# A change to a kernel

A Trainium2 kernel in raw Bass. Each change is traced through the code before it is run; then its result is given, and at the end why.

## The inputs

From the reference program:

~~~python
kernel_name = 'mk_adj_preln_d1_adj_r2_d83e45'
_drawn_inputs = setup_inputs
def setup_inputs(seed: int=0):
    np.random.seed(seed)
    _w = jnp.asarray
    def _rec_inputs():
        import jax
        import jax.numpy as jnp
        _gk = jax.random.key(seed)
        x = -0.0005207 + 1.001 * jax.random.normal(jax.random.fold_in(_gk, 1), (16, 512, 128), jnp.float32)
        _a = jax.random.bernoulli(jax.random.fold_in(_gk, 2), 0.015625, (16, 512, 512))
        _a = jnp.logical_or(_a, jnp.swapaxes(_a, -1, -2))
        _a = jnp.logical_or(_a, jnp.eye(512, dtype=bool))
        _af = _a.astype(jnp.float32)
        _af = _af * jax.random.uniform(jax.random.fold_in(_gk, 3), (16, 512, 512), jnp.float32, 0.05, 1)
        adj = _af
        return (x, adj)
    x, adj = _rec_inputs()
    def _L0_gnn_setup():
        import jax, jax.numpy as jnp
        import numpy as np
        B, N, F = (8, 512, 128)
        OUT, REL = (128, 16)
        NADJ = 7
        key = jax.random.key(seed)
        k0, k1, k2, k3, k4 = jax.random.split(key, 5)
        features = jax.random.normal(k0, (B, N, F), dtype=jnp.float32)
        A1 = jax.random.uniform(k1, (B, N, N), dtype=jnp.float32)
        A2 = jax.random.uniform(k2, (B, N, N), dtype=jnp.float32)
        W = jax.random.normal(k3, (NADJ, F + REL, OUT), dtype=jnp.float32) * 0.05
        W_edges = jnp.ones((NADJ, REL), dtype=jnp.float32)
        b = jax.random.uniform(k4, (N, OUT), dtype=jnp.float32, minval=-0.05, maxval=0.05)
        return {'features': features, 'A1': A1, 'A2': A2, 'W': W, 'W_edges': W_edges, 'b': b}
    _L0_gnn_all = _L0_gnn_setup()
    _L0_gnn_in = {k: v for k, v in _L0_gnn_all.items() if k in ('W', 'W_edges', 'b')}
    del _L0_gnn_all
    return {'x': x, 'adj': adj, 'L0_gnn_W': _L0_gnn_in['W'], 'L0_gnn_W_edges': _L0_gnn_in['W_edges'], 'L0_gnn_b': _L0_gnn_in['b']}
def setup_inputs(seed=0):
    import zlib
    import numpy as np
    out = dict(_drawn_inputs(seed))
    spreads = {'L0_gnn_W_edges': (1.0, 0.2)}
    factors = {'L0_gnn_b': 7.198}
    for name, (base, spread) in spreads.items():
        noise = np.random.default_rng([zlib.crc32(name.encode()), seed]).standard_normal(out[name].shape)
        drawn = base * np.exp(spread * noise) if base else spread * noise
        out[name] = jnp.asarray(drawn.astype(out[name].dtype))
    for name, factor in factors.items():
        out[name] = (out[name] * factor).astype(out[name].dtype)
    return out
~~~

## The kernel

This version passes the check below.

~~~python
from contextlib import ExitStack
import concourse.bass as bass
from concourse import mybir
ALU = mybir.AluOpType
ACT = mybir.ActivationFunctionType
F32 = mybir.dt.float32
F32R = mybir.dt.float32r
EPS = 1e-5
P = 128
H_RELS = (2, 5, 6)
AT_RELS = (3, 4)
A_RELS = (0, 1)
ORDER = H_RELS + AT_RELS + A_RELS
NPROD = len(ORDER)
NPB = 4
ORDER_A = A_RELS + AT_RELS
POOL_CHUNKS = 2
def gnn_kernel(nc: bass.Bass, x: bass.AP, xT: bass.AP, adj: bass.AP, adjT: bass.AP, W: bass.AP,
               W_edgesT: bass.AP, biasT: bass.AP, outT: bass.AP):
    B, N, F = x.shape
    R, FE, O = W.shape
    REL = FE - F
    C = N // P
    assert F == P and O == P and N == C * P and N <= 512 and R == NPROD and B % 2 == 0 and B >= 6
    x_dram = x.rearrange("b (c p) f -> b p c f", p=P)
    adj_dram = adj.rearrange("b (c p) m -> b p c m", p=P)
    adjT_dram = adjT.rearrange("b (c p) n -> b p c n", p=P)
    with ExitStack() as ctx:
        def sb(name, shape, dt=F32):
            return ctx.enter_context(nc.sbuf_tensor(name, shape, dt))
        def pair(name, shape, dt=F32):
            return [sb(f"{name}{i}", shape, dt) for i in range(2)]
        def bank(name):
            return ctx.enter_context(nc.psum_tensor(name, [P, 512], F32))
        def sem(name):
            return ctx.enter_context(nc.semaphore(name))
        x_sb = pair("x_sb", [P, C, F])
        xT_sb = pair("xT_sb", [P, N])
        adj_sb = pair("adj_sb", [P, C, N])
        adjT_sb = pair("adjT_sb", [P, C, N])
        norm = pair("norm", [P, C, F])
        h_hi = pair("h_hi", [P, C, F], F32R)
        h_lo = pair("h_lo", [P, C, F], F32R)
        hT_hi = pair("hT_hi", [P, N], F32R)
        hT_lo = pair("hT_lo", [P, N], F32R)
        a_hi = pair("a_hi", [P, C, N], F32R)
        a_lo = pair("a_lo", [P, C, N], F32R)
        aT_hi = pair("aT_hi", [P, C, N], F32R)
        aT_lo = pair("aT_lo", [P, C, N], F32R)
        x_bias = pair("x_bias", [P, N])
        sums = pair("sums", [P, 2, C])
        sum_parts = pair("sum_parts", [P, C, 2, 2, 2])
        sumsT = pair("sumsT", [8, N], F32R)
        best = pair("best", [P, N])
        o_sb = pair("o_sb", [P, N])
        stats = sb("stats", [P, C, 6])
        mean_var = sb("mean_var", [P, C, 2])
        var_eps = sb("var_eps", [P, C])
        std = sb("std", [P, C])
        rstd = sb("rstd", [P, C])
        wait_carrier = sb("wait_carrier", [P, 1])
        gT_hi = sb("gT_hi", [P, N], F32R)
        gT_lo = sb("gT_lo", [P, N], F32R)
        g_hi = sb("g_hi", [P, N], F32R)
        g_lo = sb("g_lo", [P, N], F32R)
        ident = sb("ident", [P, P])
        w_sb = sb("w_sb", [P, R, O])
        w_hi = sb("w_hi", [P, R, O], F32R)
        w_lo = sb("w_lo", [P, R, O], F32R)
        w_rel = sb("w_rel", [REL, R, O])
        w_edge = sb("w_edge", [REL, R])
        bias_sb = sb("bias_sb", [P, N])
        c_col = sb("c_col", [P, R])
        c_hi = sb("c_hi", [P, R], F32R)
        c_lo = sb("c_lo", [P, R])
        c_parts = sb("c_parts", [P, 4, 2, 2, 2])
        c_rows = sb("c_rows", [8, 4, O], F32R)
        bank_gT = bank("bank_gT")
        bank_g = bank("bank_g")
        bank_h = bank("bank_h")
        bank_s = bank("bank_s")
        bank_p = [bank(f"bank_p{i}") for i in range(NPB)]
        x_in = [sem(f"x_in{i}") for i in range(2)]
        xT_in = [sem(f"xT_in{i}") for i in range(2)]
        adj_in = [sem(f"adj_in{i}") for i in range(2)]
        adjT_in = [sem(f"adjT_in{i}") for i in range(2)]
        stored = [sem(f"stored{i}") for i in range(2)]
        adj0_in = [sem(f"adj0_in{c}") for c in range(C)]
        wrel_in = sem("wrel_in")
        w_in = sem("w_in")
        bias_in = sem("bias_in")
        ident_zeroed = sem("ident_zeroed")
        ident_ready = sem("ident_ready")
        w_hi_ready = sem("w_hi_ready")
        w_lo_ready = sem("w_lo_ready")
        c_psum = sem("c_psum")
        c_step = sem("c_step")
        crow_psum = sem("crow_psum")
        crow_ready = sem("crow_ready")
        stats_done = sem("stats_done")
        aggr_done = sem("aggr_done")
        vareps_ready = sem("vareps_ready")
        std_ready = sem("std_ready")
        rstd_ready = sem("rstd_ready")
        norm_ready = sem("norm_ready")
        hhi_ready = sem("hhi_ready")
        hlo_ready = sem("hlo_ready")
        xb_ready = sem("xb_ready")
        ahi_ready = sem("ahi_ready")
        alo_ready = sem("alo_ready")
        aThi_ready = sem("aThi_ready")
        aTlo_pool = sem("aTlo_pool")
        aTlo_dve = sem("aTlo_dve")
        hT_psum = sem("hT_psum")
        hThi_ready = sem("hThi_ready")
        hTlo_ready = sem("hTlo_ready")
        sumhi_ready = sem("sumhi_ready")
        sumlo_ready = sem("sumlo_ready")
        sumsT_psum = sem("sumsT_psum")
        sumsT_ready = sem("sumsT_ready")
        gT_psum = sem("gT_psum")
        gThi_ready = sem("gThi_ready")
        gTlo_ready = sem("gTlo_ready")
        g_psum = sem("g_psum")
        ghi_ready = sem("ghi_ready")
        glo_ready = sem("glo_ready")
        prod_psum = sem("prod_psum")
        best_begun = sem("best_begun")
        best_done = sem("best_done")
        out_ready = sem("out_ready")
        NBEST = NPROD - 1
        DVE_CHUNKS = C - POOL_CHUNKS
        FIRST, LAST = 2, B - 2
        def landed(b, q, skipped=0):
            return (b - q) * 8 + 16 * (1 - skipped)
        def pipeline(engine_type, step):
            for b in range(FIRST):
                step(b, b % 2, b == 0, False)
            with nc.Fori(FIRST // 2, LAST // 2, engines=[engine_type], hint_back_edge=True) as two:
                for q in range(2):
                    step(two * 2 + q, q, False, False)
            for b in range(LAST, B):
                step(b, b % 2, False, b == B - 1)
        block = ctx.enter_context(nc.Block())
        @block.sync
        def _(sp):
            def load(b, q):
                sp.wait_ge(norm_ready, b - 1)
                sp.dma_start(x_sb[q][:, :, :], x_dram[b]).then_inc(x_in[q], 16)
                sp.wait_ge(alo_ready, (b - 1) * C)
                sp.dma_start(adj_sb[q][:, :, :], adj_dram[b]).then_inc(adj_in[q], 16)
                sp.wait_ge(aTlo_pool, (b - 1) * POOL_CHUNKS)
                sp.wait_ge(aTlo_dve, (b - 1) * DVE_CHUNKS)
                sp.dma_start(adjT_sb[q][:, :, :], adjT_dram[b]).then_inc(adjT_in[q], 16)
                sp.wait_ge(xb_ready, b - 1)
                sp.dma_start(xT_sb[q][:, :], xT[b]).then_inc(xT_in[q], 16)
            def store(b, q):
                sp.wait_ge(out_ready, b + 1)
                sp.dma_start(outT[b], o_sb[q][:, :]).then_inc(stored[q], 16)
            def step(b, q, first, last):
                if not (isinstance(b, int) and b + 2 >= B):
                    load(b + 2, q)
                if not first:
                    store(b - 1, 1 - q)
            sp.dma_start(x_sb[0][:, :, :], x_dram[0]).then_inc(x_in[0], 16)
            for c in range(C):
                sp.dma_start(adj_sb[0][:, c, :], adj_dram[0][:, c, :]).then_inc(adj0_in[c], 16)
            sp.dma_start(w_sb[:, :, :], W[:, :F, :].rearrange("r f o -> f r o")).then_inc(w_in, 16)
            sp.dma_start(w_edge[:, :], W_edgesT).then_inc(wrel_in, 16)
            sp.dma_start(w_rel[:, :, :], W[:, F:, :].rearrange("r d o -> d r o")).then_inc(wrel_in, 16)
            sp.dma_start(adjT_sb[0][:, :, :], adjT_dram[0]).then_inc(adjT_in[0], 16)
            sp.dma_start(xT_sb[0][:, :], xT[0]).then_inc(xT_in[0], 16)
            sp.dma_start(bias_sb[:, :], biasT).then_inc(bias_in, 16)
            sp.dma_start(x_sb[1][:, :, :], x_dram[1]).then_inc(x_in[1], 16)
            sp.dma_start(adj_sb[1][:, :, :], adj_dram[1]).then_inc(adj_in[1], 16)
            sp.dma_start(adjT_sb[1][:, :, :], adjT_dram[1]).then_inc(adjT_in[1], 16)
            sp.dma_start(xT_sb[1][:, :], xT[1]).then_inc(xT_in[1], 16)
            pipeline(mybir.EngineType.SP, step)
            store(B - 1, (B - 1) % 2)
            for q in range(2):
                sp.wait_ge(stored[q], 16 * (B // 2))
        @block.gpsimd
        def _(pool):
            def split_adj_lo(b, q, again):
                if again:
                    pool.wait_ge(gT_psum, b - 1)
                for c in range(C):
                    pool.wait_ge(ahi_ready, b * C + c + 1)
                    nc.gpsimd.tensor_tensor(a_lo[q][:, c, :], adj_sb[q][:, c, :], a_hi[q][:, c, :].bitcast(F32),
                                            ALU.subtract).then_inc(alo_ready, 1)
            def split_adjT_lo(b, q, again):
                if again:
                    pool.wait_ge(g_psum, b - 1)
                for c in range(POOL_CHUNKS):
                    pool.wait_ge(aThi_ready, b * C + c + 1)
                    nc.gpsimd.tensor_tensor(aT_lo[q][:, c, :], adjT_sb[q][:, c, :], aT_hi[q][:, c, :].bitcast(F32),
                                            ALU.subtract).then_inc(aTlo_pool, 1)
            def add_bias(b, q, again):
                pool.wait_ge(xT_in[q], landed(b, q))
                if again:
                    pool.wait_ge(out_ready, b - 1)
                nc.gpsimd.tensor_tensor(x_bias[q][:, :], xT_sb[q][:, :], bias_sb[:, :], ALU.add).then_inc(xb_ready, 1)
            def finish(b, q, again):
                pool.wait_ge(xb_ready, b + 1)
                if again:
                    pool.wait_ge(stored[q], landed(b, q, 1))
                pool.wait_ge(best_done, (b + 1) * NBEST)
                nc.gpsimd.tensor_tensor(o_sb[q][:, :], best[q][:, :], x_bias[q][:, :], ALU.add).then_inc(out_ready, 1)
            def step(b, q, first, last):
                nb, nq, again = b + 1, 1 - q, not first
                if not first:
                    finish(b - 1, nq, not (isinstance(b, int) and b <= 2))
                if not last:
                    split_adj_lo(nb, nq, again)
                    add_bias(nb, nq, again)
                    split_adjT_lo(nb, nq, again)
            nc.gpsimd.memset(ident[:, :], 0.0).then_inc(ident_zeroed, 1)
            pool.wait_ge(ident_zeroed, 1)
            nc.gpsimd.affine_select(out=ident[:, :], in_=ident[:, :], compare_op=ALU.not_equal, fill=1.0,
                                    base=0, pattern=[[-1, P]], channel_multiplier=1).then_inc(ident_ready, 1)
            split_adj_lo(0, 0, False)
            split_adjT_lo(0, 0, False)
            pool.wait_ge(bias_in, 16)
            add_bias(0, 0, False)
            pipeline(mybir.EngineType.Pool, step)
            finish(B - 1, (B - 1) % 2, True)
        @block.scalar
        def _(act):
            def std_of(b):
                act.wait_ge(vareps_ready, b + 1)
                nc.scalar.activation(std[:, :], var_eps[:, :], ACT.Sqrt).then_inc(std_ready, 1)
            def split_adj(b, q, chunks, again):
                for c in chunks:
                    if isinstance(b, int) and b == 0:
                        act.wait_ge(adj0_in[c], 16)
                    elif c == 0:
                        act.wait_ge(adj_in[q], landed(b, q, 1 - q))
                    if again and c == 0:
                        act.wait_ge(gT_psum, b - 1)
                        act.wait_ge(sumlo_ready, b - 1)
                    nc.scalar.activation(a_hi[q][:, c, :], adj_sb[q][:, c, :], ACT.Copy,
                                         accum_out=sums[q][:, 0, c:c + 1]).then_inc(ahi_ready, 1)
            def split_adjT(b, q, again):
                act.wait_ge(adjT_in[q], landed(b, q))
                if again:
                    act.wait_ge(g_psum, b - 1)
                for c in range(C):
                    nc.scalar.activation(aT_hi[q][:, c, :], adjT_sb[q][:, c, :], ACT.Copy,
                                         accum_out=sums[q][:, 1, c:c + 1]).then_inc(aThi_ready, 1)
            def split_h(b, q, again):
                act.wait_ge(norm_ready, b + 1)
                if again:
                    act.wait_ge(g_psum, b - 1)
                nc.scalar.activation(h_hi[q][:, :, :], norm[q][:, :, :], ACT.Relu).then_inc(hhi_ready, 1)
            def split_hT(b, q, again):
                act.wait_ge(hT_psum, b + 1)
                if again:
                    act.wait_ge(prod_psum, (b - 2) * NPROD + len(H_RELS))
                nc.scalar.activation(hT_hi[q][:, :], bank_h[:, 0:N], ACT.Relu).then_inc(hThi_ready, 1)
            def split_gT(b, first):
                act.wait_ge(gT_psum, b + 1)
                if not first:
                    act.wait_ge(prod_psum, b * NPROD - len(A_RELS))
                nc.scalar.activation(gT_hi[:, :], bank_gT[:, 0:N], ACT.Copy).then_inc(gThi_ready, 1)
            def split_g(b, first):
                act.wait_ge(g_psum, b + 1)
                if not first:
                    act.wait_ge(prod_psum, b * NPROD)
                nc.scalar.activation(g_hi[:, :], bank_g[:, 0:N], ACT.Copy).then_inc(ghi_ready, 1)
            def begin_best(b, q, again):
                r = ORDER[0]
                act.wait_ge(prod_psum, b * NPROD + 1)
                if again:
                    act.wait_ge(out_ready, b - 1)
                nc.scalar.activation(best[q][:, :], bank_p[0][:, 0:N], ACT.Identity,
                                     bias=c_col[:, r:r + 1]).then_inc(best_begun, 1)
            def copy_sumsT(b, q, again):
                act.wait_ge(sumsT_psum, b + 1)
                if again:
                    act.wait_ge(prod_psum, (b - 1) * NPROD)
                nc.scalar.activation(sumsT[q][:, :], bank_s[0:8, 0:N], ACT.Copy).then_inc(sumsT_ready, 1)
            def step(b, q, first, last):
                nb, nq, again = b + 1, 1 - q, not first
                if not last:
                    split_adj(nb, nq, range(0, 3), again)
                    std_of(nb)
                split_gT(b, first)
                if not last:
                    split_h(nb, nq, again)
                    split_adj(nb, nq, range(3, C), again)
                begin_best(b, q, not (isinstance(b, int) and b < 2))
                if not last:
                    split_adjT(nb, nq, again)
                split_g(b, first)
                if first:
                    copy_sumsT(0, 0, False)
                if not last:
                    split_hT(nb, nq, again)
                    copy_sumsT(nb, nq, again)
            std_of(0)
            split_adj(0, 0, range(0, 2), False)
            split_h(0, 0, False)
            split_adj(0, 0, range(2, C), False)
            act.wait_ge(w_in, 16)
            nc.scalar.activation(w_hi[:, :, :], w_sb[:, :, :], ACT.Copy).then_inc(w_hi_ready, 1)
            split_hT(0, 0, False)
            split_adjT(0, 0, False)
            act.wait_ge(c_step, 1)
            pipeline(mybir.EngineType.Activation, step)
        @block.vector
        def _(dve):
            def layernorm(b, q, again):
                dve.wait_ge(x_in[q], landed(b, q))
                for c in range(C):
                    last = nc.vector.bn_stats(stats[:, c, :], x_sb[q][:, c, :])
                last.then_inc(stats_done, 1)
                dve.wait_ge(stats_done, b + 1)
                nc.vector.memset(wait_carrier[:, :], 0.0)
                for c in range(C):
                    last = nc.vector.bn_aggr(mean_var[:, c, :], stats[:, c, :])
                last.then_inc(aggr_done, 1)
                dve.wait_ge(aggr_done, b + 1)
                nc.vector.tensor_scalar(var_eps[:, :], mean_var[:, :, 1], EPS, None, ALU.add).then_inc(vareps_ready, 1)
                dve.wait_ge(std_ready, b + 1)
                nc.vector.reciprocal(rstd[:, :], std[:, :]).then_inc(rstd_ready, 1)
                dve.wait_ge(rstd_ready, b + 1)
                if again:
                    dve.wait_ge(hT_psum, b - 1)
                    dve.wait_ge(hhi_ready, b - 1)
                for c in range(C):
                    last = nc.vector.tensor_scalar(norm[q][:, c, :], x_sb[q][:, c, :], mean_var[:, c, 0:1],
                                                   rstd[:, c:c + 1], ALU.subtract, ALU.mult)
                last.then_inc(norm_ready, 1)
            def split_h_lo(b, q):
                dve.wait_ge(hhi_ready, b + 1)
                nc.vector.scalar_tensor_tensor(out=h_lo[q][:, :, :], in0=norm[q][:, :, :], scalar=0.0,
                                               in1=h_hi[q][:, :, :].bitcast(F32), op0=ALU.max,
                                               op1=ALU.subtract).then_inc(hlo_ready, 1)
            def split_hT_lo(b, q):
                dve.wait_ge(hThi_ready, b + 1)
                nc.vector.scalar_tensor_tensor(out=hT_lo[q][:, :], in0=bank_h[:, 0:N], scalar=0.0,
                                               in1=hT_hi[q][:, :].bitcast(F32), op0=ALU.max,
                                               op1=ALU.subtract).then_inc(hTlo_ready, 1)
            def split_adjT_lo(b, q):
                for c in range(POOL_CHUNKS, C):
                    dve.wait_ge(aThi_ready, b * C + c + 1)
                    nc.vector.tensor_tensor(aT_lo[q][:, c, :], adjT_sb[q][:, c, :], aT_hi[q][:, c, :].bitcast(F32),
                                            ALU.subtract).then_inc(aTlo_dve, 1)
            def split_gT_lo(b):
                dve.wait_ge(gThi_ready, b + 1)
                nc.vector.tensor_tensor(gT_lo[:, :], bank_gT[:, 0:N], gT_hi[:, :].bitcast(F32),
                                        ALU.subtract).then_inc(gTlo_ready, 1)
            def split_g_lo(b):
                dve.wait_ge(ghi_ready, b + 1)
                nc.vector.tensor_tensor(g_lo[:, :], bank_g[:, 0:N], g_hi[:, :].bitcast(F32),
                                        ALU.subtract).then_inc(glo_ready, 1)
            def split_sums(b, q, again):
                dve.wait_ge(ahi_ready, (b + 1) * C)
                dve.wait_ge(aThi_ready, (b + 1) * C)
                if again:
                    dve.wait_ge(sumsT_psum, b - 1)
                parts = sum_parts[q]
                s = sums[q][:, :, :].rearrange("p d c -> p c d")
                for copy in range(2):
                    last = nc.vector.tensor_copy(parts[:, :, copy, :, 0].bitcast(F32R), s)
                last.then_inc(sumhi_ready, 1)
                dve.wait_ge(sumhi_ready, b + 1)
                for copy in range(2):
                    last = nc.vector.tensor_tensor(parts[:, :, copy, :, 1], s, parts[:, :, copy, :, 0],
                                                   ALU.subtract)
                last.then_inc(sumlo_ready, 1)
            def take_best(b, q, i):
                r = ORDER[i]
                if i == 1:
                    dve.wait_ge(best_begun, b + 1)
                else:
                    dve.wait_ge(best_done, b * NBEST + i - 1)
                dve.wait_ge(prod_psum, b * NPROD + i + 1)
                if r in H_RELS:
                    op = nc.vector.scalar_tensor_tensor(out=best[q][:, :], in0=bank_p[i % NPB][:, 0:N],
                                                        scalar=c_col[:, r:r + 1], in1=best[q][:, :],
                                                        op0=ALU.add, op1=ALU.max)
                else:
                    op = nc.vector.tensor_tensor(best[q][:, :], bank_p[i % NPB][:, 0:N], best[q][:, :], ALU.max)
                op.then_inc(best_done, 1)
            def step(b, q, first, last):
                nb, nq, again = b + 1, 1 - q, not first
                if not last:
                    layernorm(nb, nq, again)
                split_gT_lo(b)
                if not last:
                    split_h_lo(nb, nq)
                take_best(b, q, 1)
                take_best(b, q, 2)
                if not last:
                    split_adjT_lo(nb, nq)
                    split_sums(nb, nq, again)
                split_g_lo(b)
                if not last:
                    split_hT_lo(nb, nq)
                for i in range(3, NPROD):
                    take_best(b, q, i)
            layernorm(0, 0, False)
            split_h_lo(0, 0)
            nc.vector.memset(c_parts[:, :, :, :, :], 0.0)
            dve.wait_ge(c_psum, 1)
            nc.vector.tensor_copy(c_col[:, :], bank_g[:, 0:R]).then_inc(c_step, 1)
            dve.wait_ge(c_step, 1)
            nc.vector.tensor_copy(c_hi[:, :], c_col[:, :]).then_inc(c_step, 1)
            dve.wait_ge(c_step, 2)
            nc.vector.tensor_tensor(c_lo[:, :], c_col[:, :], c_hi[:, :].bitcast(F32), ALU.subtract).then_inc(c_step, 1)
            dve.wait_ge(c_step, 3)
            for d, rels in enumerate((A_RELS, AT_RELS)):
                for copy, part in enumerate((c_hi[:, :].bitcast(F32), c_lo[:, :])):
                    for s in range(2):
                        last = nc.vector.tensor_copy(c_parts[:, 2 * d:2 * d + 2, copy, d, s],
                                                     part[:, rels[0]:rels[0] + 2])
            last.then_inc(c_step, 1)
            dve.wait_ge(w_hi_ready, 1)
            nc.vector.tensor_tensor(w_lo[:, :, :], w_sb[:, :, :], w_hi[:, :, :].bitcast(F32),
                                    ALU.subtract).then_inc(w_lo_ready, 1)
            split_hT_lo(0, 0)
            dve.wait_ge(crow_psum, 1)
            nc.vector.tensor_copy(c_rows[:, :, :], bank_g[0:8, :].rearrange("k (r o) -> k r o", r=4)
                                  ).then_inc(crow_ready, 1)
            split_adjT_lo(0, 0)
            split_sums(0, 0, False)
            pipeline(mybir.EngineType.DVE, step)
        @block.tensor
        def _(pe):
            def transpose_h(b, q, first):
                pe.wait_ge(norm_ready, b + 1)
                if not first:
                    pe.wait_ge(hTlo_ready, b)
                for c in range(C):
                    last = nc.tensor.transpose(bank_h[:, c * P:(c + 1) * P], norm[q][:, c, :], ident[:, :])
                last.then_inc(hT_psum, 1)
            def transpose_sums(b, q, first):
                if not first:
                    pe.wait_ge(sumsT_ready, b)
                pe.wait_ge(sumlo_ready, b + 1)
                for c in range(C):
                    last = nc.tensor.transpose(bank_s[0:8, c * P:(c + 1) * P],
                                               sum_parts[q][:, c, :, :, :].rearrange("p a b c -> p (a b c)"),
                                               ident[:, :])
                last.then_inc(sumsT_psum, 1)
            def aggregate_T(b, q, first):
                pe.wait_ge(hlo_ready, b + 1)
                if not first:
                    pe.wait_ge(gTlo_ready, b)
                for c in range(C):
                    pe.wait_ge(ahi_ready, b * C + c + 1)
                    nc.tensor.matmul(bank_gT[:, 0:N], h_hi[q][:, c, :], a_hi[q][:, c, :], start=(c == 0), stop=False)
                    nc.tensor.matmul(bank_gT[:, 0:N], h_lo[q][:, c, :], a_hi[q][:, c, :], start=False, stop=False)
                for c in range(C):
                    pe.wait_ge(alo_ready, b * C + c + 1)
                    last = nc.tensor.matmul(bank_gT[:, 0:N], h_hi[q][:, c, :], a_lo[q][:, c, :],
                                            start=False, stop=(c == C - 1))
                last.then_inc(gT_psum, 1)
            def aggregate(b, q, first):
                if not first:
                    pe.wait_ge(glo_ready, b)
                for c in range(C):
                    pe.wait_ge(aThi_ready, b * C + c + 1)
                    nc.tensor.matmul(bank_g[:, 0:N], h_hi[q][:, c, :], aT_hi[q][:, c, :], start=(c == 0), stop=False)
                    nc.tensor.matmul(bank_g[:, 0:N], h_lo[q][:, c, :], aT_hi[q][:, c, :], start=False, stop=False)
                for c in range(C):
                    if c < POOL_CHUNKS:
                        pe.wait_ge(aTlo_pool, b * POOL_CHUNKS + c + 1)
                    else:
                        pe.wait_ge(aTlo_dve, b * DVE_CHUNKS + c - POOL_CHUNKS + 1)
                    last = nc.tensor.matmul(bank_g[:, 0:N], h_hi[q][:, c, :], aT_lo[q][:, c, :],
                                            start=False, stop=(c == C - 1))
                last.then_inc(g_psum, 1)
            def product(b, q, i, first):
                r = ORDER[i]
                dst = bank_p[i % NPB][:, 0:N]
                if i == NPB:
                    pe.wait_ge(best_begun, b + 1)
                elif i > NPB:
                    pe.wait_ge(best_done, b * NBEST + i - NPB)
                elif not first:
                    pe.wait_ge(best_done, b * NBEST)
                if r in H_RELS:
                    pe.wait_ge(hTlo_ready, b + 1)
                    hi, lo = hT_hi[q], hT_lo[q]
                elif r in AT_RELS:
                    pe.wait_ge(gTlo_ready, b + 1)
                    hi, lo = gT_hi, gT_lo
                else:
                    pe.wait_ge(glo_ready, b + 1)
                    hi, lo = g_hi, g_lo
                nc.tensor.matmul(dst, w_hi[:, r, :], hi[:, :], start=True, stop=False)
                nc.tensor.matmul(dst, w_lo[:, r, :], hi[:, :], start=False, stop=False)
                last = nc.tensor.matmul(dst, w_hi[:, r, :], lo[:, :], start=False, stop=(r in H_RELS))
                if r not in H_RELS:
                    pe.wait_ge(sumsT_ready, b + 1)
                    last = nc.tensor.matmul(dst, c_rows[:, ORDER_A.index(r), :], sumsT[q][:, :],
                                            start=False, stop=True)
                last.then_inc(prod_psum, 1)
            def step(b, q, first, last):
                nb, nq = b + 1, 1 - q
                aggregate_T(b, q, first)
                if first:
                    pe.wait_ge(w_lo_ready, 1)
                for i in range(3):
                    product(b, q, i, first)
                aggregate(b, q, first)
                if first:
                    transpose_sums(0, 0, True)
                if not last:
                    transpose_h(nb, nq, False)
                product(b, q, 3, first)
                product(b, q, 4, first)
                if not last:
                    transpose_sums(nb, nq, False)
                product(b, q, 5, first)
                product(b, q, 6, first)
            pe.wait_ge(ident_ready, 1)
            transpose_h(0, 0, True)
            pe.wait_ge(wrel_in, 32)
            for r in range(R):
                last = nc.tensor.matmul(bank_g[:, r:r + 1], w_rel[:, r, :], w_edge[:, r:r + 1], start=True, stop=True)
            last.then_inc(c_psum, 1)
            pe.wait_ge(c_step, 4)
            for k in range(4):
                last = nc.tensor.transpose(bank_g[0:8, k * P:(k + 1) * P],
                                           c_parts[:, k, :, :, :].rearrange("p a b c -> p (a b c)"), ident[:, :])
            last.then_inc(crow_psum, 1)
            pe.wait_ge(crow_ready, 1)
            pipeline(mybir.EngineType.PE, step)
def kernel(x, adj, L0_gnn_W, L0_gnn_W_edges, L0_gnn_b):
    import numpy as np
    import concourse.bacc as bacc
    from concourse.bass_utils import run_bass_kernel_spmd
    batch, nodes, features = x.shape
    given = {
        "x": np.ascontiguousarray(x),
        "xT": np.ascontiguousarray(np.transpose(x, (0, 2, 1))),
        "adj": np.ascontiguousarray(adj),
        "adjT": np.ascontiguousarray(np.transpose(adj, (0, 2, 1))),
        "W": np.ascontiguousarray(L0_gnn_W),
        "W_edgesT": np.ascontiguousarray(np.transpose(L0_gnn_W_edges)),
        "biasT": np.ascontiguousarray(np.transpose(L0_gnn_b)),
    }
    nc = bacc.Bacc("TRN2", target_bir_lowering=False, num_devices=1)
    arrays, args = {}, []
    for name, a in given.items():
        arrays[f"in_{name}_dram"] = a
        args.append(nc.dram_tensor(f"in_{name}_dram", a.shape, mybir.dt.from_np(a.dtype), kind="ExternalInput").ap())
    args.append(nc.dram_tensor("out_0_dram", (batch, features, nodes), F32, kind="ExternalOutput").ap())
    gnn_kernel(nc, *args)
    r = run_bass_kernel_spmd(nc, [arrays], core_ids=[0])
    return np.ascontiguousarray(np.transpose(r.results[0]["out_0_dram"], (0, 2, 1)))
~~~

## The check

Each version is built for the chip and then run in the instruction-level simulator with its race detector on. The run must end, and the outputs must be finite and agree with the reference within bounds. A version can fail by a data race, a semaphore race, a deadlock, NaN or inf, wrong values, a read of memory that it has not written, or a refusal by the build. The simulator fills memory that was never written with NaN and refuses most reads of bytes that still belong to an earlier tile.

## Change 1, to the kernel above

~~~diff
--- before.py
+++ after.py
@@ -14,7 +14,7 @@
 NPROD = len(ORDER)
 NPB = 4
 ORDER_A = A_RELS + AT_RELS
-POOL_CHUNKS = 2
+DVE_CHUNKS = 2
 def gnn_kernel(nc: bass.Bass, x: bass.AP, xT: bass.AP, adj: bass.AP, adjT: bass.AP, W: bass.AP,
                W_edgesT: bass.AP, biasT: bass.AP, outT: bass.AP):
     B, N, F = x.shape
@@ -38,7 +38,7 @@
         xT_sb = pair("xT_sb", [P, N])
         adj_sb = pair("adj_sb", [P, C, N])
         adjT_sb = pair("adjT_sb", [P, C, N])
-        norm = pair("norm", [P, C, F])
+        h = pair("h", [P, C, F])
         h_hi = pair("h_hi", [P, C, F], F32R)
         h_lo = pair("h_lo", [P, C, F], F32R)
         hT_hi = pair("hT_hi", [P, N], F32R)
@@ -49,8 +49,8 @@
         aT_lo = pair("aT_lo", [P, C, N], F32R)
         x_bias = pair("x_bias", [P, N])
         sums = pair("sums", [P, 2, C])
-        sum_parts = pair("sum_parts", [P, C, 2, 2, 2])
-        sumsT = pair("sumsT", [8, N], F32R)
+        sum_parts = pair("sum_parts", [P, C, P // 4, 2, 2], F32R)
+        sumsT = pair("sumsT", [P, N], F32R)
         best = pair("best", [P, N])
         o_sb = pair("o_sb", [P, N])
         stats = sb("stats", [P, C, 6])
@@ -58,12 +58,14 @@
         var_eps = sb("var_eps", [P, C])
         std = sb("std", [P, C])
         rstd = sb("rstd", [P, C])
+        shift = sb("shift", [P, C])
         wait_carrier = sb("wait_carrier", [P, 1])
         gT_hi = sb("gT_hi", [P, N], F32R)
         gT_lo = sb("gT_lo", [P, N], F32R)
         g_hi = sb("g_hi", [P, N], F32R)
         g_lo = sb("g_lo", [P, N], F32R)
         ident = sb("ident", [P, P])
+        ident_r = sb("ident_r", [P, P], F32R)
         w_sb = sb("w_sb", [P, R, O])
         w_hi = sb("w_hi", [P, R, O], F32R)
         w_lo = sb("w_lo", [P, R, O], F32R)
@@ -73,8 +75,8 @@
         c_col = sb("c_col", [P, R])
         c_hi = sb("c_hi", [P, R], F32R)
         c_lo = sb("c_lo", [P, R])
-        c_parts = sb("c_parts", [P, 4, 2, 2, 2])
-        c_rows = sb("c_rows", [8, 4, O], F32R)
+        c_parts = sb("c_parts", [P, 4, P // 4, 2, 2])
+        c_rows = sb("c_rows", [P, 4, O], F32R)
         bank_gT = bank("bank_gT")
         bank_g = bank("bank_g")
         bank_h = bank("bank_h")
@@ -102,7 +104,10 @@
         vareps_ready = sem("vareps_ready")
         std_ready = sem("std_ready")
         rstd_ready = sem("rstd_ready")
-        norm_ready = sem("norm_ready")
+        shift_ready = sem("shift_ready")
+        h_ready = sem("h_ready")
+        identr_ready = sem("identr_ready")
+        parts_zeroed = sem("parts_zeroed")
         hhi_ready = sem("hhi_ready")
         hlo_ready = sem("hlo_ready")
         xb_ready = sem("xb_ready")
@@ -129,7 +134,7 @@
         best_done = sem("best_done")
         out_ready = sem("out_ready")
         NBEST = NPROD - 1
-        DVE_CHUNKS = C - POOL_CHUNKS
+        POOL_CHUNKS = C - DVE_CHUNKS
         FIRST, LAST = 2, B - 2
         def landed(b, q, skipped=0):
             return (b - q) * 8 + 16 * (1 - skipped)
@@ -145,7 +150,7 @@
         @block.sync
         def _(sp):
             def load(b, q):
-                sp.wait_ge(norm_ready, b - 1)
+                sp.wait_ge(h_ready, b - 1)
                 sp.dma_start(x_sb[q][:, :, :], x_dram[b]).then_inc(x_in[q], 16)
                 sp.wait_ge(alo_ready, (b - 1) * C)
                 sp.dma_start(adj_sb[q][:, :, :], adj_dram[b]).then_inc(adj_in[q], 16)
@@ -163,11 +168,11 @@
                 if not first:
                     store(b - 1, 1 - q)
             sp.dma_start(x_sb[0][:, :, :], x_dram[0]).then_inc(x_in[0], 16)
+            sp.dma_start(w_edge[:, :], W_edgesT).then_inc(wrel_in, 16)
+            sp.dma_start(w_rel[:, :, :], W[:, F:, :].rearrange("r d o -> d r o")).then_inc(wrel_in, 16)
             for c in range(C):
                 sp.dma_start(adj_sb[0][:, c, :], adj_dram[0][:, c, :]).then_inc(adj0_in[c], 16)
             sp.dma_start(w_sb[:, :, :], W[:, :F, :].rearrange("r f o -> f r o")).then_inc(w_in, 16)
-            sp.dma_start(w_edge[:, :], W_edgesT).then_inc(wrel_in, 16)
-            sp.dma_start(w_rel[:, :, :], W[:, F:, :].rearrange("r d o -> d r o")).then_inc(wrel_in, 16)
             sp.dma_start(adjT_sb[0][:, :, :], adjT_dram[0]).then_inc(adjT_in[0], 16)
             sp.dma_start(xT_sb[0][:, :], xT[0]).then_inc(xT_in[0], 16)
             sp.dma_start(bias_sb[:, :], biasT).then_inc(bias_in, 16)
@@ -191,7 +196,7 @@
             def split_adjT_lo(b, q, again):
                 if again:
                     pool.wait_ge(g_psum, b - 1)
-                for c in range(POOL_CHUNKS):
+                for c in range(DVE_CHUNKS, C):
                     pool.wait_ge(aThi_ready, b * C + c + 1)
                     nc.gpsimd.tensor_tensor(aT_lo[q][:, c, :], adjT_sb[q][:, c, :], aT_hi[q][:, c, :].bitcast(F32),
                                             ALU.subtract).then_inc(aTlo_pool, 1)
@@ -223,7 +228,6 @@
             pool.wait_ge(bias_in, 16)
             add_bias(0, 0, False)
             pipeline(mybir.EngineType.Pool, step)
-            finish(B - 1, (B - 1) % 2, True)
         @block.scalar
         def _(act):
             def std_of(b):
@@ -240,23 +244,32 @@
                         act.wait_ge(sumlo_ready, b - 1)
                     nc.scalar.activation(a_hi[q][:, c, :], adj_sb[q][:, c, :], ACT.Copy,
                                          accum_out=sums[q][:, 0, c:c + 1]).then_inc(ahi_ready, 1)
-            def split_adjT(b, q, again):
-                act.wait_ge(adjT_in[q], landed(b, q))
-                if again:
-                    act.wait_ge(g_psum, b - 1)
-                for c in range(C):
+            def split_adjT(b, q, chunks, again):
+                for c in chunks:
+                    if c == 0:
+                        act.wait_ge(adjT_in[q], landed(b, q))
+                        if again:
+                            act.wait_ge(g_psum, b - 1)
                     nc.scalar.activation(aT_hi[q][:, c, :], adjT_sb[q][:, c, :], ACT.Copy,
                                          accum_out=sums[q][:, 1, c:c + 1]).then_inc(aThi_ready, 1)
-            def split_h(b, q, again):
-                act.wait_ge(norm_ready, b + 1)
+            def make_h(b, q, again):
+                act.wait_ge(shift_ready, b + 1)
+                if again:
+                    act.wait_ge(hT_psum, b - 1)
+                    act.wait_ge(hlo_ready, b - 1)
+                for c in range(C):
+                    last = nc.scalar.activation(h[q][:, c, :], x_sb[q][:, c, :], ACT.Relu,
+                                                bias=shift[:, c:c + 1], scale=rstd[:, c:c + 1])
+                last.then_inc(h_ready, 1)
+                act.wait_ge(h_ready, b + 1)
                 if again:
                     act.wait_ge(g_psum, b - 1)
-                nc.scalar.activation(h_hi[q][:, :, :], norm[q][:, :, :], ACT.Relu).then_inc(hhi_ready, 1)
+                nc.scalar.activation(h_hi[q][:, :, :], h[q][:, :, :], ACT.Copy).then_inc(hhi_ready, 1)
             def split_hT(b, q, again):
                 act.wait_ge(hT_psum, b + 1)
                 if again:
                     act.wait_ge(prod_psum, (b - 2) * NPROD + len(H_RELS))
-                nc.scalar.activation(hT_hi[q][:, :], bank_h[:, 0:N], ACT.Relu).then_inc(hThi_ready, 1)
+                nc.scalar.activation(hT_hi[q][:, :], bank_h[:, 0:N], ACT.Copy).then_inc(hThi_ready, 1)
             def split_gT(b, first):
                 act.wait_ge(gT_psum, b + 1)
                 if not first:
@@ -278,19 +291,18 @@
                 act.wait_ge(sumsT_psum, b + 1)
                 if again:
                     act.wait_ge(prod_psum, (b - 1) * NPROD)
-                nc.scalar.activation(sumsT[q][:, :], bank_s[0:8, 0:N], ACT.Copy).then_inc(sumsT_ready, 1)
+                nc.scalar.activation(sumsT[q][:, :], bank_s[:, 0:N], ACT.Copy).then_inc(sumsT_ready, 1)
             def step(b, q, first, last):
                 nb, nq, again = b + 1, 1 - q, not first
                 if not last:
-                    split_adj(nb, nq, range(0, 3), again)
+                    split_adj(nb, nq, range(C), again)
+                    split_adjT(nb, nq, range(0, 2), again)
                     std_of(nb)
                 split_gT(b, first)
-                if not last:
-                    split_h(nb, nq, again)
-                    split_adj(nb, nq, range(3, C), again)
                 begin_best(b, q, not (isinstance(b, int) and b < 2))
                 if not last:
-                    split_adjT(nb, nq, again)
+                    make_h(nb, nq, again)
+                    split_adjT(nb, nq, range(2, C), again)
                 split_g(b, first)
                 if first:
                     copy_sumsT(0, 0, False)
@@ -298,18 +310,18 @@
                     split_hT(nb, nq, again)
                     copy_sumsT(nb, nq, again)
             std_of(0)
-            split_adj(0, 0, range(0, 2), False)
-            split_h(0, 0, False)
-            split_adj(0, 0, range(2, C), False)
+            split_adj(0, 0, range(0, 1), False)
+            make_h(0, 0, False)
+            split_adj(0, 0, range(1, C), False)
+            split_hT(0, 0, False)
             act.wait_ge(w_in, 16)
             nc.scalar.activation(w_hi[:, :, :], w_sb[:, :, :], ACT.Copy).then_inc(w_hi_ready, 1)
-            split_hT(0, 0, False)
-            split_adjT(0, 0, False)
+            split_adjT(0, 0, range(C), False)
             act.wait_ge(c_step, 1)
             pipeline(mybir.EngineType.Activation, step)
         @block.vector
         def _(dve):
-            def layernorm(b, q, again):
+            def variance(b, q):
                 dve.wait_ge(x_in[q], landed(b, q))
                 for c in range(C):
                     last = nc.vector.bn_stats(stats[:, c, :], x_sb[q][:, c, :])
@@ -321,28 +333,24 @@
                 last.then_inc(aggr_done, 1)
                 dve.wait_ge(aggr_done, b + 1)
                 nc.vector.tensor_scalar(var_eps[:, :], mean_var[:, :, 1], EPS, None, ALU.add).then_inc(vareps_ready, 1)
+            def scale_and_shift(b, first):
                 dve.wait_ge(std_ready, b + 1)
+                if not first:
+                    dve.wait_ge(h_ready, b)
                 nc.vector.reciprocal(rstd[:, :], std[:, :]).then_inc(rstd_ready, 1)
                 dve.wait_ge(rstd_ready, b + 1)
-                if again:
-                    dve.wait_ge(hT_psum, b - 1)
-                    dve.wait_ge(hhi_ready, b - 1)
-                for c in range(C):
-                    last = nc.vector.tensor_scalar(norm[q][:, c, :], x_sb[q][:, c, :], mean_var[:, c, 0:1],
-                                                   rstd[:, c:c + 1], ALU.subtract, ALU.mult)
-                last.then_inc(norm_ready, 1)
+                nc.vector.scalar_tensor_tensor(out=shift[:, :], in0=mean_var[:, :, 0], scalar=-1.0, in1=rstd[:, :],
+                                               op0=ALU.mult, op1=ALU.mult).then_inc(shift_ready, 1)
             def split_h_lo(b, q):
                 dve.wait_ge(hhi_ready, b + 1)
-                nc.vector.scalar_tensor_tensor(out=h_lo[q][:, :, :], in0=norm[q][:, :, :], scalar=0.0,
-                                               in1=h_hi[q][:, :, :].bitcast(F32), op0=ALU.max,
-                                               op1=ALU.subtract).then_inc(hlo_ready, 1)
+                nc.vector.tensor_tensor(h_lo[q][:, :, :], h[q][:, :, :], h_hi[q][:, :, :].bitcast(F32),
+                                        ALU.subtract).then_inc(hlo_ready, 1)
             def split_hT_lo(b, q):
                 dve.wait_ge(hThi_ready, b + 1)
-                nc.vector.scalar_tensor_tensor(out=hT_lo[q][:, :], in0=bank_h[:, 0:N], scalar=0.0,
-                                               in1=hT_hi[q][:, :].bitcast(F32), op0=ALU.max,
-                                               op1=ALU.subtract).then_inc(hTlo_ready, 1)
+                nc.vector.tensor_tensor(hT_lo[q][:, :], bank_h[:, 0:N], hT_hi[q][:, :].bitcast(F32),
+                                        ALU.subtract).then_inc(hTlo_ready, 1)
             def split_adjT_lo(b, q):
-                for c in range(POOL_CHUNKS, C):
+                for c in range(DVE_CHUNKS):
                     dve.wait_ge(aThi_ready, b * C + c + 1)
                     nc.vector.tensor_tensor(aT_lo[q][:, c, :], adjT_sb[q][:, c, :], aT_hi[q][:, c, :].bitcast(F32),
                                             ALU.subtract).then_inc(aTlo_dve, 1)
@@ -362,11 +370,11 @@
                 parts = sum_parts[q]
                 s = sums[q][:, :, :].rearrange("p d c -> p c d")
                 for copy in range(2):
-                    last = nc.vector.tensor_copy(parts[:, :, copy, :, 0].bitcast(F32R), s)
+                    last = nc.vector.tensor_copy(parts[:, :, copy, :, 0], s)
                 last.then_inc(sumhi_ready, 1)
                 dve.wait_ge(sumhi_ready, b + 1)
                 for copy in range(2):
-                    last = nc.vector.tensor_tensor(parts[:, :, copy, :, 1], s, parts[:, :, copy, :, 0],
+                    last = nc.vector.tensor_tensor(parts[:, :, copy, :, 1], s, parts[:, :, copy, :, 0].bitcast(F32),
                                                    ALU.subtract)
                 last.then_inc(sumlo_ready, 1)
             def take_best(b, q, i):
@@ -386,27 +394,33 @@
             def step(b, q, first, last):
                 nb, nq, again = b + 1, 1 - q, not first
                 if not last:
-                    layernorm(nb, nq, again)
+                    variance(nb, nq)
+                    split_adjT_lo(nb, nq)
+                    scale_and_shift(nb, False)
                 split_gT_lo(b)
-                if not last:
-                    split_h_lo(nb, nq)
                 take_best(b, q, 1)
                 take_best(b, q, 2)
                 if not last:
-                    split_adjT_lo(nb, nq)
+                    split_h_lo(nb, nq)
                     split_sums(nb, nq, again)
                 split_g_lo(b)
                 if not last:
                     split_hT_lo(nb, nq)
                 for i in range(3, NPROD):
                     take_best(b, q, i)
-            layernorm(0, 0, False)
-            split_h_lo(0, 0)
             nc.vector.memset(c_parts[:, :, :, :, :], 0.0)
+            for q in range(2):
+                last = nc.vector.memset(sum_parts[q][:, :, :, :, :].bitcast(F32), 0.0)
+            last.then_inc(parts_zeroed, 1)
+            dve.wait_ge(ident_ready, 1)
+            nc.vector.tensor_copy(ident_r[:, :], ident[:, :]).then_inc(identr_ready, 1)
+            variance(0, 0)
+            scale_and_shift(0, True)
             dve.wait_ge(c_psum, 1)
             nc.vector.tensor_copy(c_col[:, :], bank_g[:, 0:R]).then_inc(c_step, 1)
             dve.wait_ge(c_step, 1)
             nc.vector.tensor_copy(c_hi[:, :], c_col[:, :]).then_inc(c_step, 1)
+            split_h_lo(0, 0)
             dve.wait_ge(c_step, 2)
             nc.vector.tensor_tensor(c_lo[:, :], c_col[:, :], c_hi[:, :].bitcast(F32), ALU.subtract).then_inc(c_step, 1)
             dve.wait_ge(c_step, 3)
@@ -416,33 +430,38 @@
                         last = nc.vector.tensor_copy(c_parts[:, 2 * d:2 * d + 2, copy, d, s],
                                                      part[:, rels[0]:rels[0] + 2])
             last.then_inc(c_step, 1)
+            split_hT_lo(0, 0)
             dve.wait_ge(w_hi_ready, 1)
             nc.vector.tensor_tensor(w_lo[:, :, :], w_sb[:, :, :], w_hi[:, :, :].bitcast(F32),
                                     ALU.subtract).then_inc(w_lo_ready, 1)
-            split_hT_lo(0, 0)
             dve.wait_ge(crow_psum, 1)
-            nc.vector.tensor_copy(c_rows[:, :, :], bank_g[0:8, :].rearrange("k (r o) -> k r o", r=4)
+            nc.vector.tensor_copy(c_rows[:, :, :], bank_g[:, :].rearrange("k (r o) -> k r o", r=4)
                                   ).then_inc(crow_ready, 1)
             split_adjT_lo(0, 0)
             split_sums(0, 0, False)
             pipeline(mybir.EngineType.DVE, step)
+            dve.wait_ge(xb_ready, B)
+            dve.wait_ge(stored[(B - 1) % 2], landed(B - 1, (B - 1) % 2, 1))
+            dve.wait_ge(best_done, B * NBEST)
+            nc.vector.tensor_tensor(o_sb[(B - 1) % 2][:, :], best[(B - 1) % 2][:, :], x_bias[(B - 1) % 2][:, :],
+                                    ALU.add).then_inc(out_ready, 1)
         @block.tensor
         def _(pe):
             def transpose_h(b, q, first):
-                pe.wait_ge(norm_ready, b + 1)
+                pe.wait_ge(h_ready, b + 1)
                 if not first:
                     pe.wait_ge(hTlo_ready, b)
                 for c in range(C):
-                    last = nc.tensor.transpose(bank_h[:, c * P:(c + 1) * P], norm[q][:, c, :], ident[:, :])
+                    last = nc.tensor.transpose(bank_h[:, c * P:(c + 1) * P], h[q][:, c, :], ident[:, :])
                 last.then_inc(hT_psum, 1)
             def transpose_sums(b, q, first):
                 if not first:
                     pe.wait_ge(sumsT_ready, b)
                 pe.wait_ge(sumlo_ready, b + 1)
                 for c in range(C):
-                    last = nc.tensor.transpose(bank_s[0:8, c * P:(c + 1) * P],
-                                               sum_parts[q][:, c, :, :, :].rearrange("p a b c -> p (a b c)"),
-                                               ident[:, :])
+                    last = nc.tensor.matmul(bank_s[:, c * P:(c + 1) * P],
+                                            sum_parts[q][:, c, :, :, :].rearrange("p a b c -> p (a b c)"),
+                                            ident_r[:, :], start=True, stop=True)
                 last.then_inc(sumsT_psum, 1)
             def aggregate_T(b, q, first):
                 pe.wait_ge(hlo_ready, b + 1)
@@ -465,10 +484,10 @@
                     nc.tensor.matmul(bank_g[:, 0:N], h_hi[q][:, c, :], aT_hi[q][:, c, :], start=(c == 0), stop=False)
                     nc.tensor.matmul(bank_g[:, 0:N], h_lo[q][:, c, :], aT_hi[q][:, c, :], start=False, stop=False)
                 for c in range(C):
-                    if c < POOL_CHUNKS:
-                        pe.wait_ge(aTlo_pool, b * POOL_CHUNKS + c + 1)
+                    if c < DVE_CHUNKS:
+                        pe.wait_ge(aTlo_dve, b * DVE_CHUNKS + c + 1)
                     else:
-                        pe.wait_ge(aTlo_dve, b * DVE_CHUNKS + c - POOL_CHUNKS + 1)
+                        pe.wait_ge(aTlo_pool, b * POOL_CHUNKS + c - DVE_CHUNKS + 1)
                     last = nc.tensor.matmul(bank_g[:, 0:N], h_hi[q][:, c, :], aT_lo[q][:, c, :],
                                             start=False, stop=(c == C - 1))
                 last.then_inc(g_psum, 1)
@@ -502,11 +521,20 @@
                 nb, nq = b + 1, 1 - q
                 aggregate_T(b, q, first)
                 if first:
+                    pe.wait_ge(c_step, 4)
+                    for k in range(4):
+                        last = nc.tensor.transpose(bank_g[:, k * P:(k + 1) * P],
+                                                   c_parts[:, k, :, :, :].rearrange("p a b c -> p (a b c)"),
+                                                   ident[:, :])
+                    last.then_inc(crow_psum, 1)
                     pe.wait_ge(w_lo_ready, 1)
                 for i in range(3):
                     product(b, q, i, first)
+                if first:
+                    pe.wait_ge(crow_ready, 1)
                 aggregate(b, q, first)
                 if first:
+                    pe.wait_ge(identr_ready, 1)
                     transpose_sums(0, 0, True)
                 if not last:
                     transpose_h(nb, nq, False)
@@ -517,17 +545,11 @@
                 product(b, q, 5, first)
                 product(b, q, 6, first)
             pe.wait_ge(ident_ready, 1)
-            transpose_h(0, 0, True)
             pe.wait_ge(wrel_in, 32)
             for r in range(R):
                 last = nc.tensor.matmul(bank_g[:, r:r + 1], w_rel[:, r, :], w_edge[:, r:r + 1], start=True, stop=True)
             last.then_inc(c_psum, 1)
-            pe.wait_ge(c_step, 4)
-            for k in range(4):
-                last = nc.tensor.transpose(bank_g[0:8, k * P:(k + 1) * P],
-                                           c_parts[:, k, :, :, :].rearrange("p a b c -> p (a b c)"), ident[:, :])
-            last.then_inc(crow_psum, 1)
-            pe.wait_ge(crow_ready, 1)
+            transpose_h(0, 0, True)
             pipeline(mybir.EngineType.PE, step)
 def kernel(x, adj, L0_gnn_W, L0_gnn_W_edges, L0_gnn_b):
     import numpy as np
~~~

### Trace

1. The hunks, in order.
   - Constants: `POOL_CHUNKS = 2` becomes `DVE_CHUNKS = 2`, with `POOL_CHUNKS = C - DVE_CHUNKS`.
   - Buffers: `norm` becomes `h`; `sum_parts` becomes F32R `[P, C, 32, 2, 2]`; `sumsT` and `c_rows` widen to 128 rows, and `c_parts` becomes `[P, 4, 32, 2, 2]`; `shift` and `ident_r` are new.
   - Semaphores: `norm_ready` is replaced by `h_ready`; `shift_ready`, `identr_ready` and `parts_zeroed` are new.
   - Sync: x loads wait on `h_ready`; the two `wrel_in` loads move earlier.
   - Pool: takes chunks 2 and 3 of `aT_lo`; its last `finish(B - 1, ...)` is removed.
   - Scalar: `make_h` builds h and `h_hi`; `split_adjT` takes chunk ranges; the step is reordered.
   - Vector: layernorm is split into `variance` and `scale_and_shift`; memsets and `ident_r` are added; the step is reordered; a tail writes the last `o_sb` and increments `out_ready`.
   - Tensor: the sums transpose becomes an F32R matmul with `ident_r`; the c_rows transposes move into step 0; `transpose_h(0)` moves.

2. Chunk counts. With C = 4, `POOL_CHUNKS` is 2. PE waits `aTlo_dve` at 2b+1 and 2b+2 for chunks 0 and 1, and `aTlo_pool` at `b*2 + c - 2 + 1` for chunks 2 and 3. The writers increment in that order, and the sync waits `(b-1)*2` on both. The counts agree.

3. Are rows 8 to 127 of the widened operands written? `memset(c_parts...)` and `memset(sum_parts[q]...)` run first on Vector. `parts_zeroed` is never waited on. However, `variance(0, 0)` waits `stats_done`, incremented by a later Vector instruction, so the memsets have ended on that strict-FIFO engine before any `split_sums`. PE waits `sumlo_ready`, later still. `c_rows` and `sumsT` get all 128 rows from full-width transposes, and the extra rows are zero, so the product is unchanged.

4. Is `h = relu(x*rstd + shift)` well ordered? `shift = mean * -1 * rstd` follows the `rstd_ready` wait. ACT waits `shift_ready` b+1. Overwriting `rstd` and `shift` for batch b waits `h_ready >= b`, which is batch b-1 read out. Overwriting `h[q]` waits `hT_psum >= b-1` and `hlo_ready >= b-1`, its two outside readers. `h_hi` waits `h_ready`, then `g_psum >= b-1`. `var_eps` and `std` are single: Vector waited `std_ready` before the next variance, and ACT's next `std_of` waits a `vareps_ready` that Vector issues after `reciprocal`. The x reload waits `h_ready >= b-1`, batch b-2 consumed. These all close. ReLU on `bank_h` is not needed any more, since h is already nonnegative.

5. Does the new start deadlock? PE issues the c matmuls into `bank_g`, then `transpose_h(0)` when `h_ready` is 1. Vector gives `shift_ready` 1 before waiting `c_psum`, so ACT can run `make_h(0)`. `split_h_lo(0)` follows `hhi_ready` 1, and `split_hT_lo(0)` follows ACT's `split_hT(0)`. PE's `aggregate_T(0)` needs `hlo_ready` 1 and `alo_ready` 1 to 4, then `c_step` 4 holds. `crow_psum` lets Vector copy `c_rows`, and `crow_ready` is waited before `aggregate(0)` overwrites `bank_g`. The start runs through.

6. A middle step, b = 6. ACT runs `split_adj(7)` with `gT_psum >= 6` and `sumlo_ready >= 6`, then `split_adjT(7, 0..1)` with `g_psum >= 6`, all produced in earlier steps. Vector's `variance(7)` feeds `std_of(7)`; its `split_adjT_lo(7)` needs only chunks 0 and 1, which ACT issues before `std_of`. `take_best` 1 and 2 need products 0 to 2 of batch 6, whose `hlo_ready` 7 came in step 5. `split_sums(7)` needs chunks 2 and 3, which follow `make_h(7)`. PE reaches `transpose_sums(7)` after product 4, whose inputs precede that. No cycle appears.

7. Space grows little: about 4 KiB for `sum_parts`, 2 KiB for `c_parts`, 0.5 KiB for `ident_r`. The large pairs come to 96 KiB and the rest stays far from 208 KiB. Operands: `ident_r` and `sum_parts` data are written as F32R by Vector; only the exact zeros go in through a bitcast, which holds some chance of a builder complaint but no printed rule against it.

8. The tail, with B = 16. Pool now runs `step(15, 1, False, True)`, which is `finish(14, 0, ...)` alone, incrementing `out_ready` for the fifteenth time. Vector then issues its own sum with `.then_inc(out_ready, 1)`. Thus `out_ready` gets 15 increments from Pool and one from Vector. Sync uses it by count: `store(14)` waits `out_ready >= 15`, `store(15)` waits 16. Is Vector's increment ordered after Pool's fifteenth?

9. Vector's waits before it are three.
   - `xb_ready >= 16`: Pool's `add_bias(15)`, issued in Pool step 14, before `finish(14)` in step 15.
   - `stored[1] >= landed(15, 1, 1)` = 14*8 = 112: seven stores of odd batches, through batch 13. This is store(13) in Sync step 14, before `store(14)`.
   - `best_done >= 96`: Vector's own count.
   
   None includes `finish(14)`.

10. Can another chain supply the order? `begin_best(15)` waits `out_ready >= 14`, which is `finish(13)`. Vector's `take_best(15, ...)` depends on PE and on that. PE and the other ACT waits never look at `out_ready`, and `stored[0]` is not waited on by Vector. `finish(14)` waits `best_done >= 90` and `stored[0] >= 112`, and nothing downstream holds batch 15 back for it. So Pool can stand at `finish(14)` with `out_ready` at 14 while Vector raises it to 15.

11. Consequence: Sync's `wait_ge(out_ready, 15)` can be met by Vector's increment for batch 15, after which `store(14)` would read `o_sb[0]` while Pool has yet to write it. In the version before, all sixteen increments came from Pool in program order, so counts named batches. The Trainium skill says the engines run in parallel and are ordered only through semaphores, so Vector's program order says nothing about Pool.

12. Weighing. The rest of the change closes on its waits. On typical timing Pool finishes batch 14 long before Vector ends batch 15, so values would come out right, but the order is not established and the race detector runs. The fault lies first in the semaphore: two engines increment `out_ready` unordered, against a wait either can satisfy. The data overlap on `o_sb[0]` is only its consequence. Forecast: a semaphore race on `out_ready`.

Verdict before the run: it fails with a semaphore race (chance of passing: 12 in 100).

### Result

The version deadlocked.

~~~text
DeadlockException: Deadlock detected!
simulate(): machine quiescent with 9 timeline(s) still parked — deadlock:
  Core 0: PE waits for DVE, DVE waits for ACT, ACT waits for PE.
  The program has branches, so an instruction said to be still to come may never run.
  Core 0: PE is stuck at I-1197 (EventSemaphore, just before kernel.py:512): best_done (Sem157) is 2 and must be >= 6. DVE I-715 (TensorTensor, kernel.py:392) would add 1, but comes 2 instructions after I-712, where DVE is stuck; 33 more instructions would add to it.
  Core 0: DVE is stuck at I-712 (TensorTensor, kernel.py:350): hThi_ready (Sem143) is 1 and must be >= 2. ACT I-397 (Activation, kernel.py:272) would add 1, but ACT is stuck at it; 4 more instructions would add to it.
  Core 0: ACT is stuck at I-397 (Activation, kernel.py:272): hT_psum (Sem142) is 1 and must be >= 2. PE I-1237 (Matmult, kernel.py:455) would add 1, but comes 29 instructions after I-1197, where PE is stuck; 3 more instructions would add to it.
  Core 0: PL is stuck at I-205 (TensorTensor, kernel.py:213): best_done (Sem157) is 2 and must be >= 6. DVE I-715 (TensorTensor, kernel.py:392) would add 1, but comes 2 instructions after I-712, where DVE is stuck; 33 more instructions would add to it.
  Core 0: SP is stuck at I-86 (DMACopy, kernel.py:164): out_ready (Sem158) is 0 and must be >= 1. PL I-205 (Tenso
~~~

## Why change 1 failed

Another version passed the same check. Against the failing version:

~~~diff
--- before.py
+++ after.py
@@ -133,6 +133,7 @@
         best_begun = sem("best_begun")
         best_done = sem("best_done")
         out_ready = sem("out_ready")
+        last_out_ready = sem("last_out_ready")
         NBEST = NPROD - 1
         POOL_CHUNKS = C - DVE_CHUNKS
         FIRST, LAST = 2, B - 2
@@ -181,7 +182,8 @@
             sp.dma_start(adjT_sb[1][:, :, :], adjT_dram[1]).then_inc(adjT_in[1], 16)
             sp.dma_start(xT_sb[1][:, :], xT[1]).then_inc(xT_in[1], 16)
             pipeline(mybir.EngineType.SP, step)
-            store(B - 1, (B - 1) % 2)
+            sp.wait_ge(last_out_ready, 1)
+            sp.dma_start(outT[B - 1], o_sb[(B - 1) % 2][:, :]).then_inc(stored[(B - 1) % 2], 16)
             for q in range(2):
                 sp.wait_ge(stored[q], 16 * (B // 2))
         @block.gpsimd
@@ -444,7 +446,7 @@
             dve.wait_ge(stored[(B - 1) % 2], landed(B - 1, (B - 1) % 2, 1))
             dve.wait_ge(best_done, B * NBEST)
             nc.vector.tensor_tensor(o_sb[(B - 1) % 2][:, :], best[(B - 1) % 2][:, :], x_bias[(B - 1) % 2][:, :],
-                                    ALU.add).then_inc(out_ready, 1)
+                                    ALU.add).then_inc(last_out_ready, 1)
         @block.tensor
         def _(pe):
             def transpose_h(b, q, first):
@@ -523,10 +525,10 @@
                 if first:
                     pe.wait_ge(c_step, 4)
                     for k in range(4):
-                        last = nc.tensor.transpose(bank_g[:, k * P:(k + 1) * P],
+                        turn = nc.tensor.transpose(bank_g[:, k * P:(k + 1) * P],
                                                    c_parts[:, k, :, :, :].rearrange("p a b c -> p (a b c)"),
                                                    ident[:, :])
-                    last.then_inc(crow_psum, 1)
+                    turn.then_inc(crow_psum, 1)
                     pe.wait_ge(w_lo_ready, 1)
                 for i in range(3):
                     product(b, q, i, first)
~~~

In PE's `def step(b, q, first, last):` the new `if first:` block runs `last = nc.tensor.transpose(bank_g[:, k * P:(k + 1) * P], ...)`. This rebinds the parameter `last`. In step 0 it becomes an instruction object instead of False, so both later `if not last:` tests fail, and `transpose_h(1, 1, False)` and `transpose_sums(1, 1, False)` are never emitted.

The message's counts follow. `hT_psum` stays at 1 from `transpose_h(0, 0, True)`. ACT's `split_hT(1, ...)` waits for 2 (I-397). Vector's `split_hT_lo(1, ...)` then waits for `hThi_ready` 2 (I-712), ahead of `take_best(0, 0, 3)`, so `best_done` stops at 2. PE has entered step 1 and waits in `product(1, 1, 0, False)` for `best_done` 1*6 = 6 (I-1197). Its next `transpose_h` comes only later in that step.

The kernel before change 1 issued these transposes outside `step`, where `last` was another variable. Hunk 4 renames the variable to `turn` and so cures the fault. The deciding rule is Python's scoping, visible in the code; the object's truthiness is inferred, and the counts agree with it. A chip would hang too (not run): the emitted program lacks the increment, and the Trainium skill's page on hangs names unsatisfiable semaphore waits as a cause.

The trace in hindsight. Step 5 went wrong. It closed the start with "The start runs through" at `aggregate(0)`, assuming without checking that the rest of PE's step 0 still emitted its `if not last:` blocks. Reading the added `last = nc.tensor.transpose(` against the signature `def step(b, q, first, last):` would have shown the rebinding. Step 6 then ran b = 6, where `first` is False and the added block is absent, so "No cycle appears" did not cover step 0.

Step 6 also named the wrong semaphore: the H products wait on `hTlo_ready`, not `hlo_ready`.

Step 12's "The rest of the change closes on its waits" is false too: ACT's wait for `hT_psum` 2 is never met. Step 12 ranked the `out_ready` race first, though it lies at batch 15 and this deadlock stops the run while PE is in step 1. The argument for that race in steps 8 to 11 stands on the printed lines, but it was not run in this version. The passing version does not have it.

To carry over. When a loop is moved into a builder function, check each name it assigns against that function's parameters and their later tests, and trace the special first step to its end.
